# A change to a kernel

A Trainium2 kernel in Tile for eight cores. Each change is traced through the code before it is run; then its result is given, and at the end why.

## The inputs

From the reference program:

~~~python
kernel_name = 'mk_prb_d1_jaxref_r8_2a11e2'
_drawn_inputs = setup_float32
def setup_float32(seed: int=0):
    np.random.seed(seed)
    _w = jnp.asarray
    def _L0_attn_setup():
        import jax, jax.numpy as jnp
        import numpy as np
        NUM_HEADS = 16
        def _rope_tables(seq_len, head_dim, dtype):
            pos = jnp.arange(seq_len, dtype=jnp.float32)
            inv = jnp.power(10000.0, -2.0 * jnp.arange(head_dim // 2, dtype=jnp.float32) / head_dim)
            ang = pos[:, None] * inv[None, :]
            cos = jnp.repeat(jnp.cos(ang), 2, axis=-1).astype(dtype)
            sin = jnp.repeat(jnp.sin(ang), 2, axis=-1).astype(dtype)
            return (cos[None, None], sin[None, None])
        def _rotate_half_interleaved(x):
            x2 = jnp.stack([-x[..., 1::2], x[..., ::2]], axis=-1)
            return x2.reshape(x.shape)
        key = jax.random.key(0)
        k0, k1, k2, k3 = jax.random.split(key, 4)
        B, N, C = (2, 256, 128)
        s = 1.0 / np.sqrt(C)
        return {'x': jax.random.normal(k0, (B, N, C), dtype=jnp.float32), 'Wq': jax.random.normal(k1, (C, C), dtype=jnp.float32) * s, 'Wk': jax.random.normal(k2, (C, C), dtype=jnp.float32) * s, 'Wv': jax.random.normal(k3, (C, C), dtype=jnp.float32) * s}
    _L0_attn_in = _L0_attn_setup()
    def _L0_ffn_setup():
        import jax, jax.numpy as jnp
        import numpy as np
        B, S, E, H, NE, TOP_K = (4, 256, 128, 256, 8, 2)
        key = jax.random.key(0)
        ks = jax.random.split(key, 5)
        s = 0.02
        return {'x': jax.random.normal(ks[0], (B, S, E), jnp.float32), 'w1': jax.random.normal(ks[1], (NE, E, H), jnp.float32) * s, 'b1': jnp.zeros((NE, H), jnp.float32), 'w2': jax.random.normal(ks[2], (NE, H, H), jnp.float32) * s, 'b2': jnp.zeros((NE, H), jnp.float32), 'w3': jax.random.normal(ks[3], (NE, H, E), jnp.float32) * s, 'b3': jnp.zeros((NE, E), jnp.float32), 'gate_w': jax.random.normal(ks[4], (E, NE), jnp.float32) * s, 'gate_b': jnp.zeros((NE,), jnp.float32)}
    _L0_ffn_in = _L0_ffn_setup()
    _d = {'L0_attn_x': _L0_attn_in['x'], 'L0_attn_Wq': _L0_attn_in['Wq'], 'L0_attn_Wk': _L0_attn_in['Wk'], 'L0_attn_Wv': _L0_attn_in['Wv'], 'L0_ffn_w1': _L0_ffn_in['w1'], 'L0_ffn_b1': _L0_ffn_in['b1'], 'L0_ffn_w2': _L0_ffn_in['w2'], 'L0_ffn_b2': _L0_ffn_in['b2'], 'L0_ffn_w3': _L0_ffn_in['w3'], 'L0_ffn_b3': _L0_ffn_in['b3'], 'L0_ffn_gate_w': _L0_ffn_in['gate_w'], 'L0_ffn_gate_b': _L0_ffn_in['gate_b']}
    _x0 = _d['L0_attn_x']
    _d['L0_attn_x'] = jax.random.normal(jax.random.fold_in(jax.random.key(0), 1), (4, 1024, 128), dtype=_x0.dtype)
    del _x0
    return _d
def setup_float32(seed=0):
    import zlib
    import numpy as np
    out = dict(_drawn_inputs(seed))
    spreads = {'L0_ffn_b1': (0.0, 0.8),
     'L0_ffn_b2': (0.0, 0.8),
     'L0_ffn_b3': (0.0, 0.333),
     'L0_ffn_gate_b': (0.0, 0.47)}
    factors = {'L0_ffn_w1': 8.0, 'L0_ffn_w2': 8.0, 'L0_ffn_w3': 8.0, 'L0_ffn_gate_w': 2.893}
    for name, (base, spread) in spreads.items():
        noise = np.random.default_rng([zlib.crc32(name.encode()), seed]).standard_normal(out[name].shape)
        drawn = base * np.exp(spread * noise) if base else spread * noise
        out[name] = jnp.asarray(drawn.astype(out[name].dtype))
    for name, factor in factors.items():
        out[name] = (out[name] * factor).astype(out[name].dtype)
    return out
def setup_inputs():
    return {k: jnp.asarray(v).astype(jnp.bfloat16) for k, v in setup_float32(0).items()}
~~~

## The kernel

This version passes the check below.

~~~python
import contextlib
import numpy as np
import ml_dtypes
from concourse import mybir
import concourse.bass as bass
ACTF = mybir.ActivationFunctionType
ALU = mybir.AluOpType
AX = mybir.AxisListType
F32 = mybir.dt.float32
BF = mybir.dt.bfloat16
XA = (("core_a", "core_b"), None, None)
NH, D, C, NE, HID = 16, 8, 128, 8, 256
BS, NB = 64, 24
LIMIT = 64.0
NS = BS * NB
HS = NS // 2
I32 = mybir.dt.int32
I16 = mybir.dt.int16
def input_shard_spec():
    return {"L0_attn_x": XA}
def _consts():
    bf = ml_dtypes.bfloat16
    inv = np.power(10000.0, -2.0 * np.arange(4, dtype=np.float32) / 8).astype(np.float32)
    freq = inv[(np.arange(128) % 8) // 2]
    tab = np.zeros((128, 2, 2, 512), np.float32)
    col = np.arange(512)
    tok = (col % 128) * 4 + col // 128
    for h in range(2):
        ang = ((h * 512 + tok).astype(np.float32)[None, :] * freq[:, None]).astype(np.float32)
        tab[:, 0, h] = np.cos(ang)
        tab[:, 1, h] = np.sin(ang)
    ident = np.eye(128, dtype=np.float32)
    mask = np.zeros((128, 4), np.float32)
    mask[np.arange(128), (np.arange(128) % 32) // 8] = 1.0
    cb = np.zeros((128, 544), np.float32)
    cb[np.arange(128), 528 + np.arange(128) // 8] = 1.0
    cb[:, 0:128] = ident
    cb[:, 128:256] = np.arange(128)[:, None] < np.arange(128)[None, :]
    e = np.arange(8)
    cb[0:8, 256:264] = BS * (e[:, None] < e[None, :])
    cb[0:8, 264:272] = e[:, None] <= e[None, :]
    for g in range(4):
        cb[0:8, 272 + 32 * g:280 + 32 * g] = BS * (e[:, None] < e[None, :])
        cb[0:8, 400 + 32 * g:408 + 32 * g] = BS * (e[:, None] <= e[None, :])
    return tab.astype(bf), cb.astype(bf), mask
def kernel(tc, ins, outs):
    with contextlib.ExitStack() as ctx:
        _body(ctx, tc, ins, outs)
def _body(ctx, tc, ins, outs):
    nc = tc.nc
    tab_np, idb_np, mask_np = _consts()
    tab_d = nc.inline_tensor(tab_np, name="rope_tab")
    idb_d = nc.inline_tensor(idb_np, name="ident_bf")
    mask_d = nc.inline_tensor(mask_np, name="mask_f32")
    x = ins["L0_attn_x"]
    out = outs[0]
    wp = ctx.enter_context(tc.sbuf_pool(name="w", bufs=1))
    sp = ctx.enter_context(tc.sbuf_pool(name="s", bufs=2))
    fin = wp.tile([128, 4, C], BF, name="fin")
    ov = out[:, :, :].rearrange("b (h p i) c -> p (b h) i c", h=2, i=4)
    def exchange(i0, i1):
        n = i1 - i0
        every = wp.tile([128, 8, n * C], BF, name=f"every{i0}")
        with tc.collective(replica_groups=[list(range(8))], shared_outs=[every[:]], sems=1) as cc:
            (recv,) = cc.sems
            cc.remote_dma_broadcast_einops(every[:], fin[:, i0:i1, :].rearrange("p i c -> p (i c)"), remote_sem=recv, repeat="R p f -> S p R f")
            cc.wait_inc(recv, 16, acquire=[every[:]])
        nc.sync.dma_start(out=ov[:, :, i0:i1, :].rearrange("p r i c -> p r (i c)"), in_=every[:])
    ET = mybir.EngineType
    with contextlib.ExitStack() as c2:
        c2.enter_context(tc.manual_schedule(engines={ET.PE, ET.Activation, ET.DVE, ET.Pool}))
        _compute(c2, tc, ins, x, wp, sp, fin, tab_d, idb_d, mask_d, exchange)
def _compute(ctx, tc, ins, x, wp, sp, fin, tab_d, idb_d, mask_d, exchange):
    nc = tc.nc
    V, A, T, G = nc.vector, nc.scalar, nc.tensor, nc.gpsimd
    pp = ctx.enter_context(tc.psum_pool(name="ps", bufs=1))
    turn = [0]
    def ptile(shape, dt, bank, name):
        return pp.tile(shape, dt, offset=2048 * bank, bufs=1, name=name)
    def mtile(shape, dt, name):
        return ptile(shape, dt, 7, name)
    def next_bank():
        turn[0] ^= 3
        return turn[0] ^ 3
    def stile(name):
        return ptile([128, 3, 512], F32, next_bank(), name)
    xin = wp.tile([128, 2, 4, C], BF, name="xin")
    wqkv = wp.tile([128, 3, C], BF, name="wqkv")
    cb = wp.tile([128, 544], BF, name="cb")
    idb, tri, tri8 = cb[:, 0:128], cb[:, 128:256], cb[0:8, 256:272]
    tab = wp.tile([128, 2, 2, 512], BF, name="tab")
    mask = wp.tile([128, 4], F32, name="mask")
    wall = wp.tile([128, NE, 1024], BF, name="wall")
    gw = wp.tile([128, NE], BF, name="gw")
    b12 = wp.tile([128, 2, HID], BF, name="b12")
    gb = wp.tile([128, NE], BF, name="gb")
    b3 = wp.tile([NE, C], BF, name="b3")
    nc.sync.dma_start(out=xin[:], in_=x[0, :, :].rearrange("(h p i) c -> p h i c", h=2, i=4))
    half_a = A.partition_id() % 2
    nc.sync.dma_start(out=cb[:], in_=idb_d[:, :])
    for k, n in enumerate(("L0_attn_Wq", "L0_attn_Wk", "L0_attn_Wv")):
        nc.sync.dma_start(out=wqkv[:, k, :], in_=ins[n][:, :])
    nc.sync.dma_start(out=tab[:], in_=tab_d[:, :, :, :])
    G.dma_start(out=mask[:], in_=mask_d[:, :])
    half_v = V.partition_id() % 2
    G.dma_start(out=gw[:], in_=ins["L0_ffn_gate_w"][:, :])
    G.dma_start(out=gb[:], in_=ins["L0_ffn_gate_b"][None, :].to_broadcast([128, NE]))
    G.dma_start(out=b3[:], in_=ins["L0_ffn_b3"][:, :])
    nc.sync.dma_start(out=wall[:, :, 0:256], in_=ins["L0_ffn_w1"][:, :, :].rearrange("e c h -> c e h"))
    for k in range(2):
        nc.sync.dma_start(out=wall[:, :, 256 + k * 256:512 + k * 256], in_=ins["L0_ffn_w2"][:, k * 128:(k + 1) * 128, :].rearrange("e h m -> h e m"))
    for k in range(2):
        nc.sync.dma_start(out=wall[:, :, 768 + k * 128:896 + k * 128], in_=ins["L0_ffn_w3"][:, k * 128:(k + 1) * 128, :].rearrange("e h c -> h e c"))
    ones = wp.tile([128, 128], BF, name="ones")
    eps = wp.tile([128, 1], F32, name="eps")
    zr = wp.tile([128, 512], BF, name="zr")
    V.memset(zr[:], 0.0)
    def keep_warm(out, widths, start):
        for n in widths:
            T.matmul(out[:, 0:n], lhsT=zr[:, 0:128], rhs=zr[:, 0:n], start=start, stop=start, skip_group_check=True)
    dm = ptile([128, 512], F32, 5, "dm")
    keep_warm(dm, [512] * 5, True)
    warm = wp.tile([128, 1], F32, name="warm")
    V.memset(eps[:], 1e-5)
    V.memset(warm[:], 1.0)
    V.memset(ones[:], 1.0)
    A.activation(warm[:], warm[:], ACTF.Sqrt)
    vaug = wp.tile([128, 8, NH, 32], BF, name="vaug")
    io8 = wp.tile([128, NE], F32, name="io8")
    G.memset(vaug[:].bitcast(mybir.dt.uint32), 0)
    V.memset(b12[:], 0.0)
    for g in range(3):
        for l, n in enumerate(("L0_ffn_b1", "L0_ffn_b2")):
            nc.sync.dma_start(out=b12[32 * g:32 * g + NE, l, :], in_=ins[n][:, :])
    xnT = wp.tile([128, 1024], BF, name="xnT")
    xo = wp.tile([128, 4, C], BF, name="xo")
    st = [wp.tile([128, 4, 6], F32, name=f"st{h}") for h in range(2)]
    mv = [wp.tile([128, 4, 2], F32, name=f"mv{h}") for h in range(2)]
    sd = wp.tile([128, 4], F32, name="sd")
    rs = [wp.tile([128, 4], F32, name=f"rs{h}") for h in range(2)]
    nm = [wp.tile([128, 4], F32, name=f"nm{h}") for h in range(2)]
    xn = [wp.tile([128, 4, C], BF, name=f"xn{h}") for h in range(2)]
    def half(h, v):
        return xin[:, bass.ds(v if h == 0 else 1 - v, 1), :, :].rearrange("p o i c -> p (o i) c")
    def ln_stats(h, i):
        V.bn_stats(out=st[h][:, i, :], in_=half(h, half_v)[:, i, :])
    def ln_aggr(h):
        for i in range(4):
            V.bn_aggr(out=mv[h][:, i, :], in_=st[h][:, i, :])
    def ln_shift(h):
        V.scalar_tensor_tensor(out=nm[h][:], in0=mv[h][:, :, 0], scalar=-1.0, in1=rs[h][:], op0=ALU.mult, op1=ALU.mult)
    def ln_apply(h, i, eng):
        if eng is A:
            A.activation(xn[h][:, i, :], xo[:, i, :], ACTF.Identity, scale=rs[h][:, i:i + 1], bias=nm[h][:, i:i + 1])
        else:
            src = xo[:, i, :] if h == 0 else half(1, half_v)[:, i, :]
            eng.tensor_scalar(out=xn[h][:, i, :], in0=src, scalar1=rs[h][:, i:i + 1], scalar2=nm[h][:, i:i + 1], op0=ALU.mult, op1=ALU.add)
    wps = mtile([128, 3, C], BF, "wps")
    for k in range(3):
        T.transpose(wps[:, k, :], wqkv[:, k, :], idb)
    keep_warm(dm, [512] * 2, True)
    wt = wp.tile([128, 3, C], BF, name="wt")
    wr = wp.tile([128, 2, C // 2, 2], BF, name="wr")
    for i in range(4):
        ln_stats(0, i)
    A.activation(xo[:], half(0, half_a), ACTF.Copy)
    ln_aggr(0)
    A.activation(sd[:], mv[0][:, :, 1], ACTF.Sqrt, bias=eps[:])
    A.activation(wt[:], wps[:], ACTF.Copy)
    wtp = wt[:, 0:2, :].rearrange("p k (j t) -> p k j t", t=2)
    G.tensor_scalar(out=wr[:, :, :, 0], in0=wtp[:, :, :, 1], scalar1=-1.0, scalar2=None, op0=ALU.mult)
    G.tensor_copy(wr[:, :, :, 1], wtp[:, :, :, 0])
    wrf = wr[:].rearrange("p k j t -> p k (j t)")
    G.memset(vaug[:, :, :, D:D + 1], 1.0)
    mhalf = wp.tile([128, 4], F32, name="mhalf")
    G.memset(mhalf[:], -0.5)
    G.iota(io8[:], pattern=[[1, NE]], base=0, channel_multiplier=0, allow_small_or_imprecise_dtypes=True)
    ioS = wp.tile([128, NS], I16, name="ioS")
    G.iota(ioS[:], pattern=[[1, NS]], base=0, channel_multiplier=0, allow_small_or_imprecise_dtypes=True)
    ioB = wp.tile([1, NB], F32, name="ioB")
    G.iota(ioB[:], pattern=[[1, NB]], base=0, channel_multiplier=0, allow_small_or_imprecise_dtypes=True)
    ln_stats(1, 0)
    ln_stats(1, 1)
    V.reciprocal(rs[0][:], sd[:])
    ln_shift(0)
    tps = [ptile([128, 256], BF, 6, "tpa"), mtile([128, 256], BF, "tpb")]
    for i in (0, 2, 1, 3):
        ln_apply(0, i, V if i % 2 == 0 else A)
    ln_stats(1, 2)
    for i in range(4):
        T.transpose(tps[i // 2][:, (i % 2) * 128:(i % 2 + 1) * 128], xn[0][:, i, :], idb)
    V.tensor_copy(xnT[:, 0:256], tps[0][:])
    A.activation(xnT[:, 256:512], tps[1][:], ACTF.Copy)
    ln_stats(1, 3)
    ln_aggr(1)
    A.activation(warm[:], warm[:], ACTF.Exp)
    ve = wp.tile([128, 4], F32, name="ve")
    G.tensor_scalar(out=ve[:], in0=mv[1][:, :, 1], scalar1=1e-5, scalar2=None, op0=ALU.add)
    G.tensor_tensor(out=rs[1][:], in0=ve[:], in1=mhalf[:], op=ALU.pow)
    qT = wp.tile([128, 512], BF, name="qT")
    kT = wp.tile([128, 1024], BF, name="kT")
    qm = wp.tile([128, 4, 512], BF, name="qm")
    def tabs(h, c0, n):
        return tab[:, :, bass.ds(half_v if h == 0 else 1 - half_v, 1), c0:c0 + n].rearrange("p a o t -> p (a o) t")
    def qmask(h, eng, c0=0, c1=512):
        eng.tensor_scalar(out=qm[:, h, c0:c1], in0=qT[:, c0:c1], scalar1=mask[:, h:h + 1], scalar2=None, op0=ALU.mult)
    def proj(k, c0, c1, bank):
        u = ptile([128, 2, c1 - c0], F32, bank, "u%d" % bank)
        for a, w in ((0, wt), (1, wrf)):
            T.matmul(u[:, a, :], lhsT=w[:, k, :], rhs=xnT[:, c0:c1], start=(a == 0), stop=(a == 1), skip_group_check=True)
        return u
    def vproj(q, vp):
        for t in range(4):
            kt = 4 * q + t
            T.matmul(vp[:, t, :], lhsT=xnT[:, kt * 128:(kt + 1) * 128], rhs=wt[:, 2, :], start=(t == 0), stop=(t == 3), skip_group_check=True)
    def rope(u, dst, c0, c1):
        n = c1 - c0
        r = sp.tile([128, 2, 256], BF, name="rt")
        V.tensor_tensor(out=r[:, :, 0:n], in0=u[:], in1=tabs(0, c0, n), op=ALU.mult)
        return lambda: V.tensor_tensor(out=dst[:, c0:c1], in0=r[:, 0, 0:n], in1=r[:, 1, 0:n], op=ALU.add)
    uq0 = proj(0, 0, 256, 0)
    uk0 = proj(1, 0, 128, 1)
    uq1 = proj(0, 256, 512, 3)
    vp = mtile([128, 4, C], F32, "vp")
    vproj(0, vp)
    A.activation(vaug[:, 0:4, :, 0:D], vp[:].rearrange("p t (h d) -> p t h d", d=D), ACTF.Copy)
    tpx = ptile([128, 512], BF, 6, "tpx")
    for i in range(4):
        T.transpose(tpx[:, i * 128:(i + 1) * 128], xo[:, i, :], idb)
    xT = wp.tile([128, 512], BF, name="xT")
    qadd = rope(uq0, qT, 0, 256)
    kadd = rope(uk0, kT, 0, 128)
    qadd()
    kadd()
    qmask(0, V, 0, 256)
    qadd = rope(uq1, qT, 256, 512)
    qadd()
    qmask(0, V, 256, 512)
    dm2 = ptile([128, 512], F32, 5, "dm1")
    for j in range(1, 4):
        qmask(j, G)
    lgr = wp.tile([128, 5, NE], F32, name="lgr")
    QA = 384
    slots = {}
    def at(n):
        def deco(f):
            slots.setdefault(n, []).append(f)
            return f
        return deco
    rk = wp.tile([128, 2, 512], BF, name="rk")
    @at(-2)
    def _():
        gps = ptile([128, 5, NE], F32, 6, "gps")
        for i in range(4):
            T.matmul(gps[:, i, :], lhsT=xT[:, i * 128:(i + 1) * 128], rhs=gw[:], start=(i == 0), stop=False, skip_group_check=True)
        T.matmul(gps[:, 4, :], lhsT=ones[:], rhs=gw[:], start=False, stop=True, skip_group_check=True)
        V.tensor_copy(lgr[:], gps[:])
    @at(-1)
    def _():
        tp = mtile([128, 512], BF, "tp1")
        for i in range(4):
            T.transpose(tp[:, i * 128:(i + 1) * 128], xn[1][:, i, :], idb)
        V.tensor_copy(xnT[:, 512:1024], tp[:])
    @at(1)
    def _():
        kps = []
        for a in range(2):
            kps.append(ptile([128, 512], F32, 7 - a, "kp"))
            T.matmul(kps[a][:], lhsT=(wt, wrf)[a][:, 1, :], rhs=xnT[:, 512:1024], start=True, stop=True)
        for a in range(2):
            V.tensor_tensor(out=rk[:, a, :], in0=kps[a][:], in1=tabs(1, 0, 512)[:, a, :], op=ALU.mult)
        V.tensor_tensor(out=kT[:, 512:1024], in0=rk[:, 0, :], in1=rk[:, 1, :], op=ALU.add)
    @at(3)
    def _():
        vp = mtile([128, 4, C], F32, "vp1")
        vproj(1, vp)
        V.tensor_copy(vaug[:, 4:8, :, 0:D], vp[:].rearrange("p t (h d) -> p t h d", d=D))
    def bc(ap, n):
        return ap.rearrange("p (i o) -> p i o", o=1).to_broadcast([128, 4, n])
    def be(ap):
        return ap.rearrange("p (o e) -> p o e", o=1).to_broadcast([128, 4, NE])
    lg = wp.tile([128, 4, NE], F32, name="lg")
    gt = wp.tile([128, 4, NE], F32, name="gt")
    oh = wp.tile([128, 2, 4, NE], F32, name="oh")
    m8 = wp.tile([128, 4, 8], F32, name="m8")
    i8 = wp.tile([128, 4, 8], mybir.dt.uint32, name="i8")
    i8f = wp.tile([128, 4, 2], F32, name="i8f")
    gx = wp.tile([128, 4, NE + 2], F32, name="gx")
    mb = wp.tile([128, 4, NE], BF, name="mb")
    mpre = wp.tile([128, 5, NE], BF, name="mpre")
    @at(1)
    def _():
        V.tensor_tensor(out=gt[:], in0=be(lgr[:, 4, :]), in1=bc(mv[0][:, :, 0], NE), op=ALU.mult)
        V.tensor_tensor(out=gt[:], in0=lgr[:, 0:4, :], in1=gt[:], op=ALU.subtract)
        V.tensor_tensor(out=gt[:], in0=gt[:], in1=bc(rs[0][:], NE), op=ALU.mult)
        V.tensor_tensor(out=lg[:], in0=gt[:], in1=be(gb[:]), op=ALU.add)
    @at(1)
    def _():
        for i in range(4):
            V.max(out=m8[:, i, :], in_=lg[:, i, :])
        for i in range(4):
            V.max_index(out=i8[:, i, :], in_max=m8[:, i, :], in_values=lg[:, i, :])
        V.tensor_copy(i8f[:], i8[:, :, 0:2])
    @at(2)
    def _():
        for k in range(2):
            V.tensor_tensor(out=oh[:, k], in0=be(io8[:]), in1=i8f[:, :, k:k + 1].to_broadcast([128, 4, NE]), op=ALU.is_equal)
        V.tensor_tensor(out=mb[:], in0=oh[:, 0], in1=oh[:, 1], op=ALU.add)
        V.memset(mpre[:, 0, :], 0.0)
        for i in range(4):
            V.tensor_tensor(out=mpre[:, i + 1, :], in0=mpre[:, i, :], in1=mb[:, i, :], op=ALU.add)
    @at(12)
    def _():
        V.tensor_tensor(out=gx[:, :, 0:NE], in0=lg[:], in1=m8[:, :, 0:1].to_broadcast([128, 4, NE]), op=ALU.subtract)
        V.tensor_tensor(out=gx[:, :, NE:NE + 2], in0=m8[:, :, 0:2], in1=m8[:, :, 0:1].to_broadcast([128, 4, 2]), op=ALU.subtract)
    rk8 = wp.tile([128, 4, NE], F32, name="rk8")
    nbf = wp.tile([NE, 1], BF, name="nbf")
    nbb = wp.tile([NE, 128], BF, name="nbb")
    @at(5)
    def _():
        rp = mtile([128, 40], F32, "rp")
        T.matmul(rp[:, 0:32], lhsT=tri, rhs=mb[:].rearrange("p i e -> p (i e)"), start=True, stop=False, skip_group_check=True)
        T.matmul(rp[:, 0:32], lhsT=ones[:], rhs=mpre[:, 0:4, :].rearrange("p i e -> p (i e)"), start=False, stop=False, skip_group_check=True)
        T.matmul(rp[0:NE, 32:33], lhsT=mpre[:, 4, :], rhs=ones[:, 0:1], start=False, stop=True, skip_group_check=True)
        ni = wp.tile([NE, 1], I32, name="ni")
        V.tensor_scalar(out=ni[:], in0=rp[0:NE, 32:33], scalar1=float(BS - 1), scalar2=None, op0=ALU.add)
        V.tensor_scalar(out=ni[:], in0=ni[:], scalar1=6, scalar2=None, op0=ALU.logical_shift_right)
        V.tensor_copy(nbf[:], ni[:])
        V.tensor_copy(nbb[:], nbf[:].to_broadcast([NE, 128]))
        V.tensor_copy(rk8[:], rp[:, 0:32].rearrange("p (i e) -> p i e", e=NE))
    posf = wp.tile([128, 2, 4], F32, name="posf")
    posi = wp.tile([128, 2, 4], I32, name="posi")
    eoh = wp.tile([128, NS], BF, name="eoh")
    ebi = wp.tile([1, NB], I32, name="ebi")
    bcol = wp.tile([128, 2], F32, name="bcol")
    br = wp.tile([128, 16], F32, name="br")
    bhi = wp.tile([128, 1], F32, name="bhi")
    @at(6)
    def _():
        bp = mtile([128, 18], F32, "bp")
        T.matmul(bp[:, 0:16], lhsT=nbb[:], rhs=tri8, start=True, stop=False, skip_group_check=True)
        T.matmul(bp[:, 16:17], lhsT=cb[0:8, 272:400], rhs=nbf[:], start=False, stop=False, skip_group_check=True)
        T.matmul(bp[:, 17:18], lhsT=cb[0:8, 400:528], rhs=nbf[:], start=False, stop=True, skip_group_check=True)
        V.tensor_copy(br[:], bp[:, 0:16])
        V.tensor_copy(bcol[:], bp[:, 16:18])
        V.tensor_scalar(out=bhi[:], in0=bp[:, 17:18], scalar1=-1.0, scalar2=None, op0=ALU.add)
        eb = wp.tile([1, NB, NE], F32, name="eb")
        V.tensor_tensor(out=eb[:], in0=br[0:1, 8:16].rearrange("p (o e) -> p o e", o=1).to_broadcast([1, NB, NE]), in1=ioB[:].rearrange("p (b o) -> p b o", o=1).to_broadcast([1, NB, NE]), op=ALU.is_le)
        ebs = wp.tile([1, NB], F32, name="ebs")
        V.reduce_sum(out=ebs[:], in_=eb[:], axis=AX.X)
        V.tensor_scalar(out=ebi[:], in0=ebs[:], scalar1=float(NE - 1), scalar2=None, op0=ALU.min)
    wblk = wp.tile([128, NB, 1024], BF, name="wblk")
    nrm = wp.tile([NH, 4], F32, name="nrm")
    sqs = wp.tile([128, 3, 512], BF, name="sqs")
    flag = wp.tile([128, 1], I32, name="flag")
    attF = wp.tile([128, 4, C], F32, name="attF")
    G.memset(attF[:], 0.0)
    for c in range(3):
        src = qT[:] if c == 0 else kT[:, (c - 1) * 512:c * 512]
        @at(3 + c)
        def _(c=c, src=src):
            G.tensor_tensor(out=sqs[:, c, :], in0=src, in1=src, op=ALU.mult)
        @at(33 + c)
        def _(c=c):
            np_ = mtile([NH, 512], F32, "np")
            T.matmul(np_[:], lhsT=cb[:, 528:544], rhs=sqs[:, c, :], start=True, stop=True)
            V.reduce_max(out=nrm[:, c:c + 1], in_=np_[:], axis=AX.X)
    @at(36)
    def _():
        V.tensor_tensor(out=nrm[:, 1:2], in0=nrm[:, 1:2], in1=nrm[:, 2:3], op=ALU.max)
        V.tensor_tensor(out=nrm[:, 3:4], in0=nrm[:, 0:1], in1=nrm[:, 1:2], op=ALU.mult)
        nb = wp.tile([NH, 1], BF, name="nb")
        V.tensor_scalar(out=nb[:], in0=nrm[:, 3:4], scalar1=LIMIT ** 2 * D, scalar2=None, op0=ALU.is_gt)
        V.tensor_copy(ovr[:], nb[:].to_broadcast([NH, 128]))
    ovr = wp.tile([NH, 128], BF, name="ovr")
    @at(37)
    def _():
        fp = mtile([128, 1], F32, "fp")
        T.matmul(fp[:], lhsT=ovr[:], rhs=ones[0:NH, 0:1], start=True, stop=True)
        V.tensor_scalar(out=flag[:], in0=fp[:], scalar1=0.5, scalar2=None, op0=ALU.is_gt)
        V.tensor_scalar(out=nf[:], in0=fp[:], scalar1=0.5, scalar2=None, op0=ALU.is_le)
        V.tensor_scalar(out=qm[:, 2:4, QA:], in0=qm[:, 2:4, QA:], scalar1=nf[:], scalar2=None, op0=ALU.mult)
    nf = wp.tile([128, 1], F32, name="nf")
    def guarded():
        ET = mybir.EngineType
        _, (fv,) = nc.values_load_multi_w_load_instructions(flag[0:1, 0:1], engines=[ET.PE, ET.Activation, ET.DVE, ET.Pool, ET.SP], min_val=0, max_val=1, skip_runtime_bounds_check_because="the result of a comparison")
        with tc.If(fv != 0, preferred_fallthrough_block=False):
            with tc.For_i(0, NH) as h:
                qh = sp.tile([128, 512], BF, name="f_q", bufs=1)
                V.tensor_tensor(out=qh[:], in0=qT[:], in1=cb[:, bass.ds(h + 528, 1)].to_broadcast([128, 512]), op=ALU.mult)
                with tc.For_i(0, 4) as i:
                    mx = sp.tile([128, 4], F32, name="f_mx")
                    for c in range(2):
                        S = mtile([128, 512], F32, "f_s")
                        T.matmul(S[:], lhsT=qh[:, bass.ds(i * 128, 128)], rhs=kT[:, c * 512:(c + 1) * 512], start=True, stop=True)
                        V.reduce_max(out=mx[:, c:c + 1], in_=S[:], axis=AX.X)
                    V.tensor_tensor(out=mx[:, 2:3], in0=mx[:, 0:1], in1=mx[:, 1:2], op=ALU.max)
                    V.tensor_scalar(out=mx[:, 3:4], in0=mx[:, 2:3], scalar1=-D ** -0.5, scalar2=None, op0=ALU.mult)
                    P = sp.tile([128, 2, 512], BF, name="f_p", bufs=1)
                    for c in range(2):
                        S = mtile([128, 512], F32, "f_s2")
                        T.matmul(S[:], lhsT=qh[:, bass.ds(i * 128, 128)], rhs=kT[:, c * 512:(c + 1) * 512], start=True, stop=True)
                        A.activation(P[:, c, :], S[:], ACTF.Exp, scale=D ** -0.5, bias=mx[:, 3:4])
                    PT = sp.tile([128, 8, 128], BF, name="f_pt", bufs=1)
                    for c in range(2):
                        tp = mtile([128, 4, 128], BF, "f_t")
                        for t in range(4):
                            T.transpose(tp[:, t, :], P[:, c, t * 128:(t + 1) * 128], idb)
                        V.tensor_copy(PT[:, 4 * c:4 * c + 4, :], tp[:])
                    O = mtile([128, 32], F32, "f_o")
                    for kt in range(8):
                        T.matmul(O[:], lhsT=PT[:, kt, :], rhs=vaug[:, kt, bass.ds(h, 1), :].rearrange("p o d -> p (o d)"), start=(kt == 0), stop=(kt == 7))
                    rc = sp.tile([128, 1], F32, name="f_rc")
                    V.reciprocal(rc[:], O[:, D:D + 1])
                    V.tensor_scalar(out=attF[:, bass.ds(i, 1), bass.ds(h * D, D)].rearrange("p o d -> p (o d)"), in0=O[:, 0:D], scalar1=rc[:], scalar2=None, op0=ALU.mult)
    @at(6)
    def _():
        V.tensor_tensor(out=rk8[:], in0=rk8[:], in1=be(br[:, 0:NE]), op=ALU.add)
        pk = wp.tile([128, 2, 4, NE], F32, name="pk")
        for k in range(2):
            V.tensor_tensor(out=pk[:, k], in0=oh[:, k], in1=rk8[:], op=ALU.mult)
        V.reduce_sum(out=posf[:], in_=pk[:], axis=AX.X)
        V.tensor_copy(posi[:], posf[:])
        for b0 in range(0, NB, 8):
            _, ev = nc.values_load_multi_w_load_instructions(ebi[0:1, b0:b0 + 8], engines=[mybir.EngineType.SP], min_val=0, max_val=NE - 1, skip_runtime_bounds_check_because="the expert index is a clamped count of at most NE - 1")
            for b in range(8):
                nc.sync.dma_start(out=wblk[:, b0 + b, :], in_=wall[:, bass.ds(ev[b], 1), :].rearrange("p o f -> p (o f)"))
        G.tensor_scalar(out=clamp[:], in0=ioS[:], scalar1=bcol[:, 0:1], scalar2=bhi[:], op0=ALU.max, op1=ALU.min)
    clamp = wp.tile([128, NS], I16, name="clamp")
    for c in range(3):
        @at(14 + 2 * c)
        def _(c=c):
            w = slice(c * 512, (c + 1) * 512)
            V.tensor_tensor(out=eoh[:, w], in0=clamp[:, w], in1=ioS[:, w], op=ALU.is_equal)
    xs = wp.tile([128, NS], BF, name="xs")
    for c in range(3):
        ohc = wp.tile([128, 4, 512], BF, name=f"ohc{c}")
        box = []
        for i in range(4):
            @at(9 + 4 * c + i)
            def _(c=c, i=i, ohc=ohc, box=box):
                if i == 0:
                    box.append(mtile([128, 512], F32, "xp"))
                T.matmul(box[0][:], lhsT=xn[0][:, i, :], rhs=ohc[:, i, :], start=(i == 0), stop=(i == 3))
                if i == 3:
                    V.tensor_copy(xs[:, c * 512:(c + 1) * 512], box[0][:])
        for i in range(4):
            @at(7 + 4 * c + i)
            def _(c=c, i=i, ohc=ohc):
                it = ioS[:, c * 512:(c + 1) * 512]
                o2 = sp.tile([128, 512], BF, name="o2")
                V.tensor_scalar(out=ohc[:, i, :], in0=it, scalar1=posf[:, 0, i:i + 1], scalar2=None, op0=ALU.is_equal)
                V.tensor_scalar(out=o2[:], in0=it, scalar1=posf[:, 1, i:i + 1], scalar2=None, op0=ALU.is_equal)
                V.tensor_tensor(out=ohc[:, i, :], in0=ohc[:, i, :], in1=o2[:], op=ALU.add)
    hid = {}
    hps = {}
    def moe_tile(l, h, part, bank):
        hps[l, h, part] = (ptile([128, 1024 >> part], F32, bank, "hp%d" % part), bank)
    def moe_bias(l, h, part, strips):
        t, w, s0 = hps[l, h, part][0], 512 >> part, 512 * part
        for m in range(2):
            r = slice(32 * strips[m], 32 * strips[m] + 32)
            T.matmul(t[:, m * w:(m + 1) * w], lhsT=b12[r, l, m * 128:(m + 1) * 128], rhs=eoh[r, h * HS + s0:h * HS + s0 + w], start=(part == 0 or m == 0), stop=False, skip_group_check=True)
    def moe_blocks(l, h, part):
        t, w = hps[l, h, part][0], 512 >> part
        for m in range(2):
            for bb in range(w // BS):
                bl = 8 * part + bb
                b = h * (NB // 2) + bl
                dst = t[:, m * w + bb * BS:m * w + (bb + 1) * BS]
                end = bb == w // BS - 1 and (part == 0 or m == 1)
                if l == 0:
                    T.matmul(dst, lhsT=wblk[:, b, m * 128:(m + 1) * 128], rhs=xs[:, b * BS:(b + 1) * BS], start=False, stop=end, skip_group_check=True)
                else:
                    for k in range(2):
                        T.matmul(dst, lhsT=wblk[:, b, 256 + k * 256 + m * 128:384 + k * 256 + m * 128], rhs=hid_of(0, h, k, bl), start=False, stop=end and k == 1, skip_group_check=True)
    def moe_mm(l, h):
        if l == 0:
            b0 = next_bank()
            for part in range(2):
                moe_tile(0, h, part, b0 + 2 * part)
            moe_bias(0, h, 0, (0, 1))
            moe_bias(0, h, 1, (2, 2))
            if h == 1:
                moe_tile(1, 0, 0, 6)
                moe_bias(1, 0, 0, (0, 1))
            moe_blocks(0, h, 0)
            moe_blocks(0, h, 1)
        elif h == 0:
            moe_blocks(1, 0, 0)
            moe_tile(1, 0, 1, hps[0, 0, 1][1])
            moe_tile(1, 1, 0, hps[0, 0, 0][1])
            moe_bias(1, 0, 1, (0, 0))
            moe_bias(1, 1, 0, (1, 2))
            moe_blocks(1, 0, 1)
        else:
            moe_tile(1, 1, 1, hps[0, 1, 1][1])
            moe_blocks(1, 1, 0)
            moe_bias(1, 1, 1, (2, 2))
            moe_blocks(1, 1, 1)
        return [hps[l, h, part][0] for part in range(2)]
    def hid_of(l, h, k, bl):
        t = hid[l, h][bl // 8]
        return t[:, k, (bl % 8) * BS:(bl % 8 + 1) * BS]
    def moe_act(l, h, S):
        t = [wp.tile([128, 2, 512 >> u], BF, name=f"hid{l}{h}{u}") for u in range(2)]
        A.activation(t[0][:], S[0][:].rearrange("p (m t) -> p m t", m=2), ACTF.Gelu)
        A.activation(t[1][:], S[1][:].rearrange("p (m t) -> p m t", m=2), ACTF.Gelu)
        hid[l, h] = t
    acc = wp.tile([128, 4, C], F32, name="acc")
    att = wp.tile([128, 4, C], F32, name="att")
    ysb = wp.tile([128, NS // 128, C], BF, name="ysb")
    yd = nc.dram_tensor("y_rows", [NS, C], BF)
    ysel = wp.tile([128, 2, 4, C], BF, name="ysel")
    gw2 = wp.tile([128, 4, 2], F32, name="gw2")
    done = []
    def gate_weights():
        gs = wp.tile([128, 4], F32, name="gs")
        V.reduce_sum(out=gs[:], in_=gx[:, :, 0:NE], axis=AX.X)
        V.reciprocal(gs[:], gs[:])
        V.tensor_tensor(out=gw2[:], in0=gx[:, :, NE:NE + 2], in1=bc(gs[:], 2), op=ALU.mult)
    MOE_AT = 23
    def l3(r):
            yp = mtile([128, 4, C], F32, "yp")
            for t in range(4):
                T.matmul(yp[:, t, :], lhsT=eoh[0:NE, (4 * r + t) * 128:(4 * r + t + 1) * 128], rhs=b3[:], start=(t == 0), stop=False, skip_group_check=True)
            for t in range(4):
                for u in range(2):
                    b = 2 * (4 * r + t) + u
                    h, bl = divmod(b, NB // 2)
                    for k in range(2):
                        T.matmul(yp[u * 64:u * 64 + 64, t, :], lhsT=hid_of(1, h, k, bl), rhs=wblk[:, b, 768 + k * 128:896 + k * 128], start=False, stop=(t == 3 and k == 1), skip_group_check=True)
            V.tensor_copy(ysb[:, 4 * r:4 * r + 4, :], yp[:])
            if r == 0:
                keep_warm(ptile([128, 512], F32, 6, "dm2"), [512] * 3, True)
            if r == 2:
                nc.sync.dma_start(out=yd[:, :].rearrange("(t p) c -> p t c", p=128), in_=ysb[:])
                for i in range(4):
                    for k in range(2):
                        G.indirect_dma_start(out=ysel[:, k, i, :], out_offset=None, in_=yd[:, :], in_offset=bass.IndirectOffsetOnAxis(ap=posi[:, k, i:i + 1], axis=0))
    slots.setdefault(MOE_AT + 2, []).append(lambda: l3(0))
    slots.setdefault(MOE_AT + 3, []).append(lambda: l3(1))
    def add_up(j, ni):
        a, b = rows(att, 0, ni, j), rows(acc, 0, ni, j)
        V.copy_predicated(out=a, mask=flag[:].rearrange("p (o u) -> p o u", o=1).to_broadcast([128, 4 * ni, D]), data=rows(attF, 0, ni, j))
        V.tensor_tensor(out=rows(fin, 0, ni, j), in0=a, in1=b, op=ALU.add)
    @at(MOE_AT + 19)
    def combine():
        for i in range(4):
            V.scalar_tensor_tensor(out=acc[:, i, :], in0=ysel[:, 0, i, :], scalar=gw2[:, i, 0:1], in1=xo[:, i, :], op0=ALU.mult, op1=ALU.add)
            V.scalar_tensor_tensor(out=acc[:, i, :], in0=ysel[:, 1, i, :], scalar=gw2[:, i, 1:2], in1=acc[:, i, :], op0=ALU.mult, op1=ALU.add)
        hv = [t[:, 3, :].rearrange("p (g j d) -> p j g d", g=4, j=4)[:, 2:4] for t in (acc, attF)]
        V.tensor_tensor(out=hv[0], in0=hv[0], in1=hv[1], op=ALU.add)
        for j, ni in list(done):
            add_up(j, ni)
        done.append("all")
    full = [((j, kt, g), 0, 512) for j in range(2) for kt in range(8) for g in range(4)]
    part = [((j, kt, g), 0, QA) for j in (2, 3) for kt in range(8) for g in range(4)]
    groups = []
    for lst in (full, part):
        cuts = list(range(0, 61, 3)) + [62, 64]
        for i0, i1 in zip(cuts, cuts[1:]):
            groups.append([(*b, m, 0) for m, b in enumerate(lst[i0:i1])])
    chunks = [(j, hk, g) for j in (2, 3) for hk in range(2) for g in range(4)]
    for i in range(0, 16, 3):
        grp = [((j, 4 * hk + t, g), QA, 128, m, 128 * t) for m, (j, hk, g) in enumerate(chunks[i:i + 3]) for t in range(4)]
        groups.append(sorted(grp, key=lambda b: (b[0][0], b[4], b[3])))
    pv, todo, late, live = {}, [], [], [None, False]
    def new_pv(j, q0):
        if q0:
            return pv.get((2, q0)) or ptile([128, 2, 4, 16], F32, 6, "pvb")
        return ptile([128, 512], F32, 6, "pv") if j < 2 else ptile([128, 3, 4, 16], F32, 6, "pva")
    def do_pv(final=False, units=99):
        first = True
        seen = []
        while todo:
            if todo[0][1] not in seen:
                seen.append(todo[0][1])
            if len(seen) > units:
                return
            ((j, kt, g), q0, nq, m, c), pt = todo[0]
            if (j, q0) not in pv:
                if not first and not final:
                    return
                pv[j, q0] = new_pv(j, q0)
            first = False
            todo.pop(0)
            o = pv[j, q0]
            if q0:
                T.matmul(o[:, j - 2, g, :], lhsT=pt[:, m, c:c + nq], rhs=vaug[:, kt, 4 * g + j, 0:16], start=(j == 2 and kt + g == 0), stop=(j == 3 and kt == 7 and g == 3), skip_group_check=True)
                continue
            end = kt == 7 and g == 3
            if j >= 2:
                live[:] = [o[:].rearrange("p i g d -> p (i g d)"), kt > 0 and not end]
                for i in range(3):
                    T.matmul(o[:, i, g, :], lhsT=pt[:, m, i * 128:(i + 1) * 128], rhs=vaug[:, kt, 4 * g + j, 0:16], start=(kt + g + i == 0), stop=(end and i == 2), skip_group_check=True)
                if end:
                    finish_a(j)
                continue
            live[:] = [o, kt > 0 and not end]
            T.matmul(o[32 * g:32 * g + 32, 0:nq], lhsT=vaug[:, kt, 4 * g + j, :], rhs=pt[:, m, c:c + nq], start=(kt == 0), stop=(kt == 7))
            if end:
                ot = wp.tile([128, 512], BF, name=f"ot{j}")
                V.tensor_copy(ot[:], o[:])
                late.append((j, ot))
    def rows(t, i0, i1, j):
        return t[:].rearrange("p i (g j d) -> p (i g) j d", g=4, j=4)[:, 4 * i0:4 * i1, j, :]
    def scale(o, rc, dst):
        V.reciprocal(rc, o[:, :, D])
        V.tensor_tensor(out=dst, in0=o[:, :, 0:D], in1=rc.rearrange("p (n o) -> p n o", o=1).to_broadcast([128, rc.shape[1], D]), op=ALU.mult)
    def finish(j, ot):
        op = mtile([128, 16, 32], BF, "op")
        for i in range(4):
            T.transpose(op[:, 4 * i:4 * i + 4, :].rearrange("p g d -> p (g d)"), ot[:, i * 128:(i + 1) * 128], idb)
        rc = sp.tile([128, 16], F32, name="rc")
        scale(op, rc[:], rows(att, 0, 4, j))
        done.append((j, 4))
    def finish_a(j):
        rc = sp.tile([128, 16], F32, name="rc")
        scale(pv[j, 0][:].rearrange("p i g d -> p (i g) d"), rc[:, 0:12], rows(att, 0, 3, j))
        done.append((j, 3))
        if "all" in done:
            add_up(j, 3)
        if j == 3:
            exchange(0, 3)
    def finish_b():
        o = pv[3, QA]
        rc = wp.tile([128, 2, 4], F32, name="rcb")
        V.reciprocal(rc[:], o[:, :, :, D])
        ab = wp.tile([128, 2, 4, D], F32, name="attb")
        V.scalar_tensor_tensor(out=ab[:], in0=o[:, :, :, 0:D], scalar=nf[:], in1=rc[:].rearrange("p j (g o) -> p j g o", o=1).to_broadcast([128, 2, 4, D]), op0=ALU.mult, op1=ALU.mult)
        hv = [t[:, 3, :].rearrange("p (g j d) -> p j g d", g=4, j=4)[:, 2:4] for t in (fin, acc)]
        V.tensor_tensor(out=hv[0], in0=ab[:], in1=hv[1], op=ALU.add)
        exchange(3, 4)
    units = groups[:MOE_AT] + [(0, 0), (0, 1), (1, 0), (1, 1)] + groups[MOE_AT:]
    sps = {}
    def do_s(n):
        if n >= len(units):
            return
        if not isinstance(units[n], list):
            sps[n] = moe_mm(*units[n])
            return
        sps[n] = stile("sps")
        for (j, kt, g), q0, nq, m, c in units[n]:
            T.matmul(sps[n][:, m, c:c + nq], lhsT=kT[32 * g:32 * g + 32, kt * 128:(kt + 1) * 128], rhs=qm[32 * g:32 * g + 32, j, q0:q0 + nq], start=True, stop=True)
    def do_s0(c0):
        S = stile("sps")
        for (j, kt, g), _, _, m, _ in units[0]:
            T.matmul(S[:, m, c0:c0 + 256], lhsT=kT[32 * g:32 * g + 32, kt * 128:(kt + 1) * 128], rhs=qm[32 * g:32 * g + 32, j, c0:c0 + 256], start=True, stop=True)
        return S
    sp0 = do_s0(0)
    uk1 = proj(1, 128, 256, 7)
    keep_warm(dm2, [512] * 3, True)
    sps[0] = do_s0(256)
    rope(uk1, kT, 128, 256)()
    uk2 = proj(1, 256, 512, 7)
    V.tensor_copy(xT[:], tpx[:])
    kadd = rope(uk2, kT, 256, 512)
    ln_shift(1)
    kadd()
    ln_apply(1, 0, V)
    pt0 = sp.tile([128, 3, 512], BF, name="pt", bufs=6)
    A.activation(pt0[:, :, 0:256], sp0[:, :, 0:256], ACTF.Exp, scale=D ** -0.5)
    do_s(1)
    for f in slots.pop(-2):
        f()
    for i in range(1, 4):
        ln_apply(1, i, V)
    for n, grp in enumerate(units):
        fl = list(late)[:1] if n in (MOE_AT + 7, MOE_AT + 9) or n > MOE_AT + 13 else []
        if not isinstance(grp, list):
            if n == MOE_AT:
                A.activation(gx[:], gx[:], ACTF.Exp)
                gate_weights()
            moe_act(*grp, sps[n])
        else:
            pt = pt0 if n == 0 else sp.tile([128, 3, 512], BF, name="pt", bufs=6)
            L = max(b[3] for b in grp) + 1
            w0, w = 256 * (n == 0), max(b[4] + b[2] for b in grp)
            A.activation(pt[:, 0:L, w0:w], sps[n][:, 0:L, w0:w], ACTF.Exp, scale=D ** -0.5)
            todo.extend((b, pt) for b in grp)
        if n == MOE_AT - 2:
            do_pv()
        do_s(n + 2)
        if n == 0:
            keep_warm(ptile([128, 512], F32, 6, "dm3"), [512] * 2, True)
            for f in slots.pop(-1):
                f()
        if n == 2:
            keep_warm(mtile([128, 512], F32, "dm4"), [512] * 4, True)
        if n == MOE_AT + 6:
            l3(2)
        elif n > 2 and not MOE_AT - 1 <= n < MOE_AT + 4:
            do_pv(units=1 if n == 3 else 2)
        if live[1] and (6 < n < 21 or MOE_AT + 6 <= n < MOE_AT + 9):
            keep_warm(live[0], [512, 128] if n < 9 else [192], False)
        for a in fl:
            late.remove(a)
            finish(*a)
        for f in slots.pop(n, []):
            f()
        if n == 40:
            guarded()
    do_pv(True)
    assert not slots, sorted(slots)
    assert not late
    finish_b()
~~~

## The check

Each version is built for the chip and then run in the instruction-level simulator with its race detector on. The run must end, and the outputs must be finite and agree with the reference within bounds. A version can fail by a data race, a semaphore race, a deadlock, NaN or inf, wrong values, a read of memory that it has not written, or a refusal by the build. The simulator fills memory that was never written with NaN and refuses most reads of bytes that still belong to an earlier tile. Tile gives a tile its slot at its first write; tiles of one tag take their slots in the order in which the code first writes them, while other ready work may be reordered; a deadlock over slots is found when the kernel is built.

## Change 1, to the kernel above

~~~diff
--- before.py
+++ after.py
@@ -129,7 +129,7 @@
     io8 = wp.tile([128, NE], F32, name="io8")
     G.memset(vaug[:].bitcast(mybir.dt.uint32), 0)
     V.memset(b12[:], 0.0)
-    for g in range(3):
+    for g in range(4):
         for l, n in enumerate(("L0_ffn_b1", "L0_ffn_b2")):
             nc.sync.dma_start(out=b12[32 * g:32 * g + NE, l, :], in_=ins[n][:, :])
     xnT = wp.tile([128, 1024], BF, name="xnT")
@@ -421,10 +421,10 @@
             V.tensor_tensor(out=pk[:, k], in0=oh[:, k], in1=rk8[:], op=ALU.mult)
         V.reduce_sum(out=posf[:], in_=pk[:], axis=AX.X)
         V.tensor_copy(posi[:], posf[:])
-        for b0 in range(0, NB, 8):
+        for w0, w1, b0 in [(w0, w1, b0) for w0, w1 in ((0, 768), (768, 1024)) for b0 in range(0, NB, 8)]:
             _, ev = nc.values_load_multi_w_load_instructions(ebi[0:1, b0:b0 + 8], engines=[mybir.EngineType.SP], min_val=0, max_val=NE - 1, skip_runtime_bounds_check_because="the expert index is a clamped count of at most NE - 1")
             for b in range(8):
-                nc.sync.dma_start(out=wblk[:, b0 + b, :], in_=wall[:, bass.ds(ev[b], 1), :].rearrange("p o f -> p (o f)"))
+                nc.sync.dma_start(out=wblk[:, b0 + b, w0:w1], in_=wall[:, bass.ds(ev[b], 1), w0:w1].rearrange("p o f -> p (o f)"))
         G.tensor_scalar(out=clamp[:], in0=ioS[:], scalar1=bcol[:, 0:1], scalar2=bhi[:], op0=ALU.max, op1=ALU.min)
     clamp = wp.tile([128, NS], I16, name="clamp")
     for c in range(3):
@@ -480,23 +480,23 @@
             for part in range(2):
                 moe_tile(0, h, part, b0 + 2 * part)
             moe_bias(0, h, 0, (0, 1))
-            moe_bias(0, h, 1, (2, 2))
+            moe_bias(0, h, 1, (2, 3))
             if h == 1:
                 moe_tile(1, 0, 0, 6)
-                moe_bias(1, 0, 0, (0, 1))
+                moe_bias(1, 0, 0, (2, 3))
             moe_blocks(0, h, 0)
             moe_blocks(0, h, 1)
         elif h == 0:
             moe_blocks(1, 0, 0)
             moe_tile(1, 0, 1, hps[0, 0, 1][1])
             moe_tile(1, 1, 0, hps[0, 0, 0][1])
-            moe_bias(1, 0, 1, (0, 0))
-            moe_bias(1, 1, 0, (1, 2))
+            moe_bias(1, 0, 1, (0, 1))
+            moe_bias(1, 1, 0, (2, 3))
             moe_blocks(1, 0, 1)
         else:
             moe_tile(1, 1, 1, hps[0, 1, 1][1])
             moe_blocks(1, 1, 0)
-            moe_bias(1, 1, 1, (2, 2))
+            moe_bias(1, 1, 1, (0, 1))
             moe_blocks(1, 1, 1)
         return [hps[l, h, part][0] for part in range(2)]
     def hid_of(l, h, k, bl):
~~~

### Trace

1. The diff, hunk by hunk.
 - Hunk 1: the `b12` load loop runs `g` to 3, so rows 96..103 of the [128, 2, 256] tile are loaded as well.
 - Hunk 2: the gather of `wall` into `wblk` is split into columns 0:768 and 768:1024, 24 copies each. `ebi` is loaded into SP registers six times instead of three.
 - Hunk 3: `moe_bias` strips change. (0,h,1) goes (2,2) to (2,3); (1,0,0) goes (0,1) to (2,3); (1,0,1) goes (0,0) to (0,1); (1,1,0) goes (1,2) to (2,3); (1,1,1) goes (2,2) to (0,1). These choose the partitions of `b12` and `eoh`, hence the PE row tile; the PSUM destinations stay.

2. Hunk 1, are rows 96..127 of `b12` defined? `V.memset(b12[:], 0.0)` covers all 128 rows and stands before the DMAs. For g = 0 the DMA writes rows 0..7, for g = 2 rows 64..71, for g = 3 rows 96..103, inside 128. Rows 104..127 stay 0. The DMA-after-memset overlap is on one tile, so Tile orders it. Closed.

3. Is `eoh` valid on rows 96..127? The columns come from `bcol`, made with `cb[0:8, 272:400]` and `cb[0:8, 400:528]`. `_consts` fills 272+32g..280+32g for `g in range(4)`, so g = 3 fills columns 368..375, which are output partitions 96..103. Rows 96..103 therefore hold each expert's start and end like the other strips. Row 104 has bcol 0 and `bhi` = -1; `clamp` = min(max(i,0),-1) = -1, which equals no i >= 0, so `eoh` is 0 there. The products over 32 rows are right numerically. Start partition 96 is a permitted tile position. Closed.

4. Hunk 2, does the split cover everything? The pairs are (0,768) x b0 = 0, 8, 16, then (768,1024) x 0, 8, 16. First trip: `wblk[:, 0..7, 0:768]`; fourth: `wblk[:, 0..7, 768:1024]`; last: blocks 16..23, columns 768:1024. The source is [128, 1, 768] flattened to [128, 768], matching the destination. Every column is written once. Readers: layer 0 uses 0:256, layer 1 uses 256 + k*256 + m*128 up to 768, `l3` uses 768:1024. All fall in one piece each, and Tile orders each read after its writer. Names `w0`, `w1` are local to that slot function, so the later `w0` in the unit loop is untouched.

5. Are six register loads too many? Each gives eight SP values, used by the eight copies straight after. Register allocation is done by the layer below and its capacity is not in the printed lines, so nothing is concluded from it.

6. Hunk 3: which banks do the two `m` of one `moe_bias` reach? `moe_tile` gives [128, 1024 >> part] F32. Part 0: 4096 bytes, two banks; w = 512, so m = 0 fills the first bank and m = 1 the second. Part 1: 2048 bytes, one bank; w = 256, so m = 0 fills columns 0:256 and m = 1 columns 256:512 of the same bank.

7. Part 0 calls after the change. (0,h,0) with (0,1): banks b0 and b0+1, one row tile each. (1,0,0) with (2,3): banks 6 and 7, one row tile each. (1,1,0) with (2,3): two banks again. Different row tiles meet different banks, so nothing collides within these calls.

8. Part 1 call for unit (0,0): `next_bank()` returns 0 or 3 as b0, and part 1 lies at bank b0 + 2. The first matmul is `b12[64:96]` with `eoh[64:96]`, N = 256, into columns 0:256 with start=True; the next is `b12[96:128]` with `eoh[96:128]`, N = 256, into columns 256:512 of that same bank, all 128 output partitions. Row tiles are 2 and 3.

9. Does anything order these two? Both are on TensorE, adjacent in the queue, with no instruction between on the bank. The TensorE page says row tiles at distinct row groups run concurrently, with starts about 4 ns apart. In-order start is thus not separation: 256 columns stream for over 100 ns. The PSUM page says different row tiles may not access one bank at the same time, that software must synchronise them, and that two such TensorE writes raise `PSUM_COLLISION` at four or more fp32 columns.

10. Does Tile close it? Its bank tracker gives two TensorE instructions queue order only, named as insufficient across row tiles; the advice is one PSUM tile per row tile. Here both row tiles share one PSUM tile, and no semaphore is placed by the code. Disjoint columns do not help, since the rule goes by bank and quadrant. The suspicion stands.

11. Was the old form free of this? With (2,2), both matmuls used row group 64..95, so they shared a row tile and could not run side by side. The same held for (0,0) and the last (2,2). The duplicate strip fell exactly on the one-bank tiles, and the score matmuls likewise keep one `g` per bank: a chunk's four pieces at one `m` share `g`.

12. Other part 1 calls: (0,1,1) with (2,3), (1,0,1) with (0,1) and (1,1,1) with (0,1) each repeat the pattern, in banks reused from hps. The `moe_blocks` matmuls that follow use 128 rows, overlapping every strip, so they bring no second distinct row tile of the same mode.

13. Weighing: the data paths of hunks 1 and 2 hold, and the strip values are numerically equal. The riskiest access is the second bias matmul of part 1, on row tile 3 into the bank row tile 2 is still writing. It is met in the first MoE unit on every schedule, as the pair is adjacent on one queue and unsynchronised. The forecast is a PSUM bank conflict between two TensorE writes, reported as a race.

Verdict before the run: it fails with a data race (chance of passing: 6 in 100).

### Result

The version failed with a data race.

~~~text
concourse.bass_interp.WorkerRaceCondition: Worker process crashed during simulation: 1 (exit code 1), 2 (exit code 1), 3 (exit code 1), 4 (exit code 1), 5 (exit code 1), 6 (exit code 1), 7 (exit code 1), 8 (exit code 1)
Worker 1 raised bass_rust.PsumBankConflict: PSUM bank conflict (core 0): PE WRITE(hp1_861) and the earlier PE WRITE(hp1_861) both use PSUM bank 2, partitions 0-31, and nothing orders them: the earlier instruction is PE instruction #450 and engine PE is only synchronized with PE instructions through #416. PSUM collision: two Tensor Engine matmuls from different row tiles (stationary operands at SBUF partitions 64 and 96, tiling mode 32x128) write the same PSUM bank quadrant (partitions 0-127 and 0-127) without ordering. The PE array runs different row tiles of one tiling mode concurrently; on t [cut]
Prior Instruction I-864 :  PE Matmult out=[dt.float32@hp1_861_set:[[512, 128], [1, 256]]] in=[dt.bfloat16@eoh_285_set+98816:[[1536, 32], [1, 256]], dt.bfloat16@b12_113_set+32768:[[512, 32], [1, 128]]] start_tensor_calc=True stop_tensor_calc=False tile_size=(32, 128) tile_position=(64, 0) ldweights=False  layer=timed_kernel
Current Instruction I-865 :  PE Matmult out=[dt.float32@hp1_861_set+256:[[512, 128], [1, 256]]] in=[dt.bfloat16@eoh_285_set+147968:[[1536, 32], [1, 256]], dt.bfloat16@b12_113_set+49280:[[512, 32], [1, 128]]] start_tensor_calc=False stop_tensor_calc=False tile_size=(32, 128) tile_position=(96, 0) ldweights=False  layer=timed_kernel
Prior Instruction Traceback:
File "kernel.py", line 48, in kernel
_body(ctx, tc, ins, outs)
File "kernel.py", line 72, in _body
_compute(c2, tc, ins, x, wp, sp, fin, tab_d, idb_d, mask_d, exchange)
File "kernel.py", line 684, in _compute
do_s(n + 2)
~~~

## Trying a fix

Steps 8 to 10 found it: I-864 at `tile_position=(64, 0)` and I-865 at (96, 0) write `hp1_861`, bank 2, unordered. Each part 1 call needs one strip for both `m`; step 12's other calls need the same. Part 0 keeps two strips.

~~~diff
--- before.py
+++ after.py
@@ -481,5 +481,5 @@
                 moe_tile(0, h, part, b0 + 2 * part)
             moe_bias(0, h, 0, (0, 1))
-            moe_bias(0, h, 1, (2, 3))
+            moe_bias(0, h, 1, (2, 2))
             if h == 1:
                 moe_tile(1, 0, 0, 6)
@@ -491,5 +491,5 @@
             moe_tile(1, 0, 1, hps[0, 0, 1][1])
             moe_tile(1, 1, 0, hps[0, 0, 0][1])
-            moe_bias(1, 0, 1, (0, 1))
+            moe_bias(1, 0, 1, (0, 0))
             moe_bias(1, 1, 0, (2, 3))
             moe_blocks(1, 0, 1)
@@ -497,5 +497,5 @@
             moe_tile(1, 1, 1, hps[0, 1, 1][1])
             moe_blocks(1, 1, 0)
-            moe_bias(1, 1, 1, (0, 1))
+            moe_bias(1, 1, 1, (0, 0))
             moe_blocks(1, 1, 1)
         return [hps[l, h, part][0] for part in range(2)]
~~~

Both matmuls of every part 1 call now share a row tile, so queue order suffices in their one bank. The two strips of each part 0 call meet separate banks, and strip 96..127 stays in use there. No tile, byte or instruction count changes. What remains is a second fault hidden behind the first, in the split gather or where layer 1 takes over banks; the trace shows no such fault, so passing is likely. Chance of passing: 91 in 100.

The patched version passed the check.

The run confirms that one row tile per one-bank tile clears the conflict, and that the rest of the change passes with it; the patched version was not run on a chip. The patch cures the fault and adds no wait. It gives up the second strip in the part 1 calls: two lines return to their old values, and the third uses `(0, 0)` where the kernel had `(2, 2)`.

## Why change 1 failed

The deciding rule is in the Trainium skill's PSUM page: different row tiles of one tiling mode may not write one bank quadrant at the same time, and software has to order them. The original lines were protected by repeating the strip wherever both `m` share a bank.

A chip would be harmed: that page measured error 1004 for such writes at four or more fp32 columns, and each here has 256.

The trace in hindsight. The forecast was right, by the right cause. Steps 8 to 10 decided it, and they hold.

One slip is in step 12: "in banks reused from hps" is true of (1,0,1) and (1,1,1), but (0,1,1) takes its bank from `b0 + 2 * part` after a fresh `next_bank()`; with unit (0,0) at b0 = 0 that is bank 5. Its two strips still share that bank. The failing run stopped before it reported on the three later pairs. The register doubt of step 5 is settled: the patched version keeps the six loads and builds.

To carry over. When a change moves the partition strip of small-K matmuls, list for each pair the stationary operand's start partition and the PSUM bank and 32-partition quadrants written: two different row tiles of one tiling mode with no ordering between them must not write one bank quadrant, even for disjoint columns.
